# A change to a kernel

A Trainium2 kernel in raw Bass. Each change is traced through the code before it is run; then its result is given, and at the end why.

## The inputs

The reference program's inputs, by name, type and shape:

~~~text
x: float32 [2, 1024, 256]
ctx_1024: float32 [2, 77, 256]
L0_xattn_W_attn: float32 [256, 768]
L0_xattn_b_attn: float32 [768]
L0_xattn_W_proj: float32 [256, 256]
L0_xattn_b_proj: float32 [256]
L0_ffn_W_fc: float32 [1024, 256]
L0_ffn_ln_w: float32 [1024]
L0_ffn_ln_b: float32 [1024]
L0_ffn_W_proj: float32 [256, 1024]
~~~

## The kernel

This version passes the check below. Parts that the changes do not touch are left out, as marked.

~~~python
from contextlib import ExitStack
import concourse.bass as bass
from concourse import mybir
F32 = mybir.dt.float32
BF16 = mybir.dt.bfloat16
F16 = mybir.dt.float16
ALU = mybir.AluOpType
ACT = mybir.ActivationFunctionType
AX = mybir.AxisListType
B, T, D = 2, 1024, 256
MEM = 77
NH, HD = 16, 16
H = 1024
P = 128
KD = D // P
HG = 4
GB = NH // HG
NG = B * GB
S = MEM + T
KB = -(-S // P)
LAST = S - (KB - 1) * P
SP = 1104
CH = 512
NC = B * T // CH
CB = T // CH
TT = CH // P
HJ = H // P
LN_EPS = 1e-5
TERN_EPS = 1e-6
BIG = -1e30
LOWEST = -3.0e38
PAIRS = [(0, 0), (0, 1), (0, 2), (1, 0), (1, 1), (2, 0)]
KR = len(PAIRS) * HD
KM = KR + 3
BLOCKS = [[0, 3, 1, 2, 4], [0, 7, 1, 6, 2, 5, 3, 4, 8]]
STEPS = []
for _c in range(CB):
# ... lines 38 to 41 left out
NS = len(STEPS)
CEND = [max(s for s, st in enumerate(STEPS) if st[0] == c) for c in range(CB)]
DIAG = []
for _c, _j, _col, _tok, _w in STEPS:
    _a, _b = max(_tok, _j * P - MEM), min(_tok + _w, _j * P - MEM + P)
    DIAG.append((_a - _tok, _b - _a) if _b > _a else None)
NDIAG = sum(d is not None for d in DIAG)
UNITS = []
for _c in range(CB):
    _u = []
    for _i in range(_c * TT, (_c + 1) * TT):
        _n = MEM + P * (_i + 1)
        _u += [(_i, _s, _s * CH, min(CH, _n - _s * CH)) for _s in range(-(-_n // CH))]
    _u.sort(key=lambda u: u[3])
    _steps = sorted((n for n, st in enumerate(STEPS) if st[0] == _c), key=lambda n: (-STEPS[n][4], n))
    _steps.remove(CEND[_c])
    _mine = dict(zip(_steps, _u[1:])) | {CEND[_c]: _u[0]}
    UNITS += [_mine[n] for n in sorted(_mine)]
NU = len(UNITS)
assert NU == NS
UA = sum(u[0] < TT for u in UNITS)
MSLOTS = max(u[1] for u in UNITS) + 1
LOADS = len(PAIRS)
PRIME, DMA_PRIME = 1, 16
PB = 4
LAG = 2
def build(nc, x, ctx_in, w_attn, b_attn, w_proj, b_proj, w_fc, ln_w, ln_b, w_out, out):
    q_scr = nc.dram_tensor("q_scr", [NG, HG, HD, 3, T], BF16).ap()
    k_scr = nc.dram_tensor("k_scr", [NG, HG, HD, 3, SP], BF16).ap()
    v_scr = nc.dram_tensor("v_scr", [NG, KB * P, 2 * HG * HD], F32).ap()
    y_scr = nc.dram_tensor("y_scr", [B, GB, P, T], F32).ap()
    m_scr = nc.dram_tensor("m_scr", [3, HG * TT, P], BF16).ap()
# ... lines 74 to 78 left out
    with ExitStack() as es:
        def sb(name, shape, dt=F32):
            return es.enter_context(nc.sbuf_tensor(name, shape, dt))
        def sem(name):
            return es.enter_context(nc.semaphore(name))
        def sems(name, n):
            return [sem(f"{name}{i}") for i in range(n)]
        ps = es.enter_context(nc.psum_tensor("ps", [P, 8, CH], F32))
        ident = sb("ident", [P, P])
        identh = sb("identh", [P, P], BF16)
# ... lines 89 to 104 left out
        stq_m = [sb(f"stq_m{i}", [P, HG, T], BF16) for i in range(2)]
        stk_m = [sb(f"stk_m{i}", [P, HG, SP], BF16) for i in range(2)]
        stq_e = [sb(f"stq_e{i}", [P, HG, T], BF16) for i in range(2)]
        stk_e = [sb(f"stk_e{i}", [P, HG, SP], BF16) for i in range(2)]
        vst = [sb(f"vst{i}", [P, KB, HG, 2 * HD]) for i in range(2)]
        probs = [sb(f"probs{i}", [P, HG, CH]) for i in range(PB)]
        window = sb("window", [P, S], BF16)
        junk = [sb(f"junk{i}", [P, CH], BF16) for i in range(2)]
        mpart = [sb(f"mpart{i}", [P, HG, TT, MSLOTS]) for i in range(CB)]
        negm = sb("negm", [P, HG * TT])
        mres = sb("mres", [P, HG * TT])
        mparts = sb("mparts", [P, 3, HG * TT], BF16)
        mrows = sb("mrows", [3 * HG * TT, P], BF16)
# ... lines 118 to 145 left out
        def room(t, first, shape, dt=F32):
            v = t[:, :, :].rearrange("p a b -> p (a b)").bitcast(F32)
            a, b = shape
            words = a * b // (1 if dt == F32 else 2)
            v = v[:, first:first + words]
            return (v if dt == F32 else v.bitcast(dt)).rearrange("p (a b) -> p a b", b=b)
# ... lines 152 to 173 left out
        dve_w, dve_a, dve_b, pool_own = sem("dve_w"), sem("dve_a"), sem("dve_b"), sem("pool_own")
# ... lines 175 to 184 left out
        r_ready, v_full, v_ready = sem("r_ready"), sem("v_full"), sem("v_ready")
        qk_st, v_st = sems("qk_st", 2 * KD), sems("v_st", TT)
        m_ld = sems("m_ld", 2)
        e_ld = sems("e_ld", 2)
        vs_ld = sems("vs_ld", 2)
        mx_full, mx_read = sems("mx_full", 2), sems("mx_read", 2)
        mp_ready, mt_full, mr_ready = sem("mp_ready"), sem("mt_full"), sem("mr_ready")
        mr_st, mr_ld = sem("mr_st"), sem("mr_ld")
        sc_full, pr_ready, sel_ready = sems("sc_full", 2), sems("pr_ready", 2), sems("sel_ready", 2)
        pv_done = sem("pv_done")
# ... lines 195 to 198 left out
        pj_full, x2_ready, dve_x, x2c_ready = sem("pj_full"), sem("x2_ready"), sem("dve_x"), sem("x2c_ready")
# ... lines 200 to 204 left out
        XT = ps[:, 0:2, :]
        QK = [ps[:, 2, :], ps[:, 3, :], ps[:, 6, :], ps[:, 7, :]]
        VV = [ps[:, 4, 0:D], ps[:, 5, 0:D]]
        CT = ps[:, 6, 0:B * KD * MEM]
        WT = [ps[:, 6, :].bitcast(F16), ps[:, 7, :].bitcast(F16)]
        CC = [ps[:, 0, 0:D], ps[:, 1, 0:D]]
        SC = [ps[:, 0:2, :], ps[:, 2:4, :]]
        MX = [ps[:, 4, :], ps[:, 5, :]]
        ACC = ps[:, 6, :]
        MT = ps[0:3 * HG * TT, 7, 0:P // 2].bitcast(BF16)
        YT = [ps[:, 0:2, :], ps[:, 2:4, :]]
        AT, LN = ps[:, 0:2, :], ps[:, 2:4, :]
        FC = [ps[:, 4, :], ps[:, 5, :]]
        FO = ps[:, 6:8, :]
        block = es.enter_context(nc.Block())
        def not_first(n):
            return not isinstance(n, int) or n > 0
        def prime(eng, value, *signals):
            for signal in signals:
                eng.sem_inc(signal, value)
        def wait_apart(eng, signal, count):
            if not isinstance(count, int):
                count = eng.to_reg(count)
            eng.wait_ge(const_ready, 6)
            eng.wait_ge(signal, count)
        def wait_all(eng, *waits):
            waits = [(sig, count if isinstance(count, int) else eng.to_reg(count)) for sig, count in waits]
            for signal, count in waits:
                eng.wait_ge(signal, count)
        def occ(i, off):
            return i + off // 2
        @block.sync
        def _(sp):
            prime(sp, PRIME, *sc_full)
            def load_x(n):
                if not_first(n):
                    sp.wait_ge(xn_ready, TT * n)
                sp.dma_start(x_a[:, :, :], x_ch[n]).then_inc(x_ld, 16)
# ... lines 243 to 246 left out
            sp.dma_start(bqk[:, :], b_attn[0:2 * D].rearrange("(m p) -> p m", p=P),
                         allow_slow_non_contiguous=True).then_inc(qkvw_ld, 16)
            sp.dma_start(bv[:, :], b_attn[2 * D:3 * D].partition_broadcast(P)).then_inc(qkvw_ld, 16)
            sp.dma_start(raw_fc, w_fc.rearrange("(p j) d -> p j d", j=HJ)).then_inc(fc_ld, 16)
# ... lines 251 to 265 left out
            v_tiles = v_st_view[:, MEM:S].rearrange("b (c i p) g d -> b c i p g d", i=TT, p=P)
            def store_chunk(n, more):
                for m in range(2 * KD):
                    sp.wait_ge(p3_ready, 2 * KD * n + m + 1)
                    dst = (q_tiles if m < KD else k_tiles)[n // CB, n % CB, m % KD]
                    sp.dma_start(dst, parts[m][:, :, :]).then_inc(qk_st[m], 16)
                    if m == 1 and more:
                        load_x(n + 2)
                for tt in range(TT):
                    sp.wait_ge(v_ready, TT * n + tt + 1)
                    sp.dma_start(v_tiles[n // CB, n % CB, tt],
                                 vtile[:, tt, :, :].rearrange("p (g h) d -> p g (h d)", g=GB)).then_inc(v_st[tt], 16)
            def stored(chunks):
                for done in qk_st + v_st:
                    sp.wait_ge(done, 16 * chunks)
            def load_stack(q_dst, k_dst, g, done):
                for r, (qa, ka) in enumerate(PAIRS):
                    rows = slice(r * HD, (r + 1) * HD)
                    sp.dma_start(q_dst[rows, :, :], q_scr[g, :, :, qa, :].rearrange("h d t -> d h t")).then_inc(done, 16)
                    sp.dma_start(k_dst[rows, :, 0:S], k_scr[g, :, :, ka, 0:S].rearrange("h d t -> d h t"))\
                        .then_inc(done, 16)
            def load_values(v_dst, g, done):
                sp.dma_start(v_dst[:, 0:KB - 1, :, :].rearrange("p j h d -> p j (h d)"),
                             v_scr[g, 0:(KB - 1) * P, :].rearrange("(j p) d -> p j d", p=P)).then_inc(done, 16)
                sp.dma_start(v_dst[0:LAST, KB - 1, :, :].rearrange("p h d -> p (h d)"),
                             v_scr[g, (KB - 1) * P:S, :]).then_inc(done, 16)
            def copy_stack(par, loads, *before):
                wait_all(sp, *before, (m_ld[par], 16 * 2 * LOADS * loads))
                sp.dma_start(stq_e[par][0:KR, :, :], stq_m[par][0:KR, :, :]).then_inc(e_ld[par], 16)
                sp.dma_start(stk_e[par][0:KR, :, 0:S], stk_m[par][0:KR, :, 0:S]).then_inc(e_ld[par], 16)
            def place_max_rows(par, c, q):
                sp.wait_ge(mr_ready, q + 1)
                sp.dma_start(m_scr.rearrange("a r t -> (a r) t"), mrows[:, :]).then_inc(mr_st, 16)
                sp.wait_ge(mr_st, 16 * q + 16)
                sp.dma_start(stq_e[par][KR:KM, :, c * CH:(c + 1) * CH],
                             m_scr.rearrange("a (h i) t -> a h (i t)", h=HG)).then_inc(mr_ld, 16)
            with sp.Fori(0, NC - 2) as n:
                store_chunk(n, True)
# ... lines 304 to 311 left out
            load_values(vst[0], 0, vs_ld[0])
            copy_stack(0, 1)
            stored(NC)
            place_max_rows(0, 0, 0)
            def slot(i, u, more_m, more_e):
                g = 2 * i + u
                place_max_rows(u, 1, 2 * g + 1)
                if more_e:
                    copy_stack(1 - u, occ(i, u + 1) + 1, (sc_full[1], PRIME + NS * g))
                if more_m:
                    wait_all(sp, (mx_full[1], 2 * NU * (g + 1)), (e_ld[u], 16 * 2 * (i + 1)))
                    load_stack(stq_m[u], stk_m[u], g + 2, m_ld[u])
                if more_e:
                    sp.wait_ge(pv_done, PB + NS * g)
                    load_values(vst[1 - u], g + 1, vs_ld[1 - u])
                sp.wait_ge(y_ready[0], PRIME + g + 1)
                sp.dma_start(y_scr[g // GB, g % GB, :, 0:CH], ystage[0][:, :]).then_inc(y_st[0], 16)
                if more_e:
                    place_max_rows(1 - u, 0, 2 * g + 2)
                sp.wait_ge(y_ready[1], PRIME + g + 1)
                sp.dma_start(y_scr[g // GB, g % GB, :, CH:T], ystage[1][:, :]).then_inc(y_st[1], 16)
            with sp.Fori(0, NG // 2 - 1) as i:
                slot(i, 0, True, True)
# ... lines 335 to 337 left out
            for c in range(CB):
                sp.wait_ge(y_st[c], DMA_PRIME + 16 * NG)
            y_ch = y_scr.rearrange("b g p (c t) -> b c p g t", c=CB)
            def load(n):
                if not_first(n):
                    sp.wait_ge(yt_full, 2 * n)
                sp.dma_start(yraw[:, :, :], y_ch[n // CB, n % CB]).then_inc(c_ld, 16)
                if not_first(n):
                    sp.wait_ge(xb_ready, n)
                sp.dma_start(x_a[:, :, :], x_ch[n]).then_inc(x3_ld, 16)
            def store(n):
                sp.wait_ge(o_ready, TT * n + TT)
                sp.dma_start(out_ch[n], o_t[:, :, :]).then_inc(o_st, 16)
# ... lines 351 to 359 left out
        def _(pool):
# ... lines 361 to 381 left out
            def token_deviations(n):
                pool.wait_ge(ve_ready, n + 1)
                pool.tensor_tensor(rs[:, :], ve[:, :], nhalf[:, :], ALU.pow).then_inc(rs_ready, 1)
            def third_parts(n):
                for m in range(2 * KD):
                    pool.wait_ge(p2_ready, 2 * KD * n + m + 1)
                    pool.tensor_tensor(parts[m][:, 2, :], resid[m][:, :], parts[m][:, 1, :],
                                       ALU.subtract).then_inc(p3_ready, 1)
# ... lines 390 to 400 left out
            def slot(i, u):
                g = 2 * i + u
                for s, (c, j, col, tok, w) in enumerate(STEPS):
                    if DIAG[s] is None:
                        continue
                    a, dw = DIAG[s]
                    rows = P if j < KB - 1 else LAST
                    for k in range(2):
                        wait_apart(pool, pr_ready[k], PRIME + NS * g + s + 1)
                        part = probs[(NS * u + s) % PB][0:rows, 2 * k:2 * k + 2, a:a + dw]
                        pool.affine_select(out=part, in_=part, compare_op=ALU.is_ge, fill=0.0,
                                           base=tok + a + MEM - P * j, pattern=[[0, 2], [1, dw]],
                                           channel_multiplier=-1).then_inc(sel_ready[k], 1)
# ... lines 414 to 418 left out
            def with_bias(n):
                pool.wait_ge(x3_ld, 16 * n + 16)
                if not_first(n):
                    pool.wait_ge(x2_ready, 2 * n)
                pool.tensor_tensor(xb[:, :, :], x_a[:, :, :],
                                   bpr[:, :].rearrange("p (o d) -> p o d", o=1).to_broadcast([P, TT, D]),
                                   ALU.add).then_inc(xb_ready, 1)
            def deviations(n):
                pool.wait_ge(ve3, n + 1)
                pool.tensor_tensor(rs[:, :], ve[:, :], nhalf[:, :], ALU.pow).then_inc(rs3, 1)
            def hidden_deviations(n, pair):
                pool.wait_ge(ve4, 2 * n + pair + 1)
                pool.tensor_tensor(rs_h[pair][:, :], ve_h[pair][:, :], nhalf[:, 0:2], ALU.pow).then_inc(rs4, 1)
            def squares(n):
                for j in range(HG):
                    pool.wait_ge(gel_ready, HJ * n + j + 1)
                    pool.tensor_tensor(sq[0][:, j, :], gel[j], gel[j], ALU.mult).then_inc(sq_ready[0], 1)
            def with_c2(n):
                if not_first(n):
                    pool.wait_ge(o_ready, TT * n)
                pool.tensor_tensor(x2c[:, :, :], x2[:, :, :],
                                   c2[:, :].rearrange("p (o d) -> p o d", o=1).to_broadcast([P, TT, D]),
                                   ALU.add).then_inc(x2c_ready, 1)
# ... lines 442 to 455 left out
        def _(act):
# ... lines 457 to 460 left out
            def turned_chunk(n):
                act.wait_ge(xT_full, n + 1)
                if not_first(n):
                    act.wait_ge(v_full, TT * n)
                for k in range(KD):
                    act.activation(xnT[:, k, :], XT[:, k, :], ACT.Copy).then_inc(xT_evac, 1)
            def first_parts(n):
                for m in range(2 * KD):
                    act.wait_ge(qk_full, 2 * KD * n + m + 1)
                    if not_first(n):
                        act.wait_ge(qk_st[m], 16 * n)
                    act.activation(parts[m][:, 0, :], QK[m], ACT.Identity, bias=bqk[:, m:m + 1]).then_inc(p1_ready, 1)
# ... lines 473 to 489 left out
            def slot(i, u):
                g = 2 * i + u
                def save(c):
                    act.wait_ge(pv_done, PB + NS * g + CEND[c] + 1)
                    act.wait_ge(y_st[c], DMA_PRIME + 16 * g)
                    act.activation(ystage[c][:, :], ACC, ACT.Copy).then_inc(y_ready[c], 1)
                for s, (c, j, col, tok, w) in enumerate(STEPS):
                    rows = P if j < KB - 1 else LAST
                    for k in range(2):
                        act.wait_ge(sc_full[k], PRIME + NS * g + s + 1)
                        act.wait_ge(pv_done, NS * g + s + 1)
                        act.activation(probs[(NS * u + s) % PB][0:rows, 2 * k:2 * k + 2, 0:w], SC[k][0:rows, :, 0:w],
                                       ACT.Exp, scale=HD ** -0.5).then_inc(pr_ready[k], 1)
                    if s == CEND[0] + LAG:
                        save(0)
                save(1)
# ... lines 506 to 508 left out
            with act.Fori(0, NC) as n:
# ... lines 510 to 518 left out
                for j in range(HG, HJ):
                    act.wait_ge(gel_ready, HJ * n + j + 1)
                    act.activation(sq[1][:, j % HG, :], gel[j], ACT.Square).then_inc(sq_ready[1], 1)
        @block.vector
        def _(dve):
            prime(dve, DMA_PRIME, o_st)
            own = [0]
            def chain(ins, signal=dve_w):
                own[0] += 1
                ins.then_inc(signal, 1)
                dve.wait_ge(signal, own[0])
            for par in range(2):
                dve.memset(stk_e[par][KR:KM, :, :], 1.0).then_inc(ones_ready, 1)
            dve.wait_ge(ctx_ld, 16 * B)
            dve.tensor_copy(vctx[:, :, :, 0:HD], ctx_t[:, :, :].rearrange("p b (h d) -> p b h d", d=HD))\
# ... lines 534 to 538 left out
            def token_statistics(n):
                dve.wait_ge(x_ld, 16 * n + 16)
                for tt in range(TT):
                    dve.bn_stats(stats[:, tt, :], x_a[:, tt, :]).then_inc(dve_a, 1)
                wait_apart(dve, dve_a, 2 * TT * n + TT)
                for tt in range(TT):
                    dve.bn_aggr(mv[:, tt, :], stats[:, tt, :]).then_inc(dve_a, 1)
                dve.wait_ge(dve_a, 2 * TT * n + 2 * TT)
                dve.tensor_scalar(ve[:, :], mv[:, :, 1], LN_EPS, None, ALU.add).then_inc(ve_ready, 1)
            def normalise_tokens(n):
                dve.wait_ge(rs_ready, n + 1)
                if not_first(n):
                    dve.wait_ge(xT_full, n)
                for tt in range(TT):
                    dve.tensor_scalar(xn[:, tt, :], x_a[:, tt, :], mv[:, tt, 0:1], rs[:, tt:tt + 1],
                                      ALU.subtract, ALU.mult).then_inc(xn_ready, 1)
            def second_parts(n, tiles):
                for m in tiles:
                    dve.wait_ge(p1_ready, 2 * KD * n + m + 1)
                    if not_first(n):
                        dve.wait_ge(p3_ready, 2 * KD * (n - 1) + m + 1)
                    dve.scalar_tensor_tensor(resid[m][:, :], QK[m], bqk[:, m:m + 1], parts[m][:, 0, :],
                                             ALU.add, ALU.subtract).then_inc(r_ready, 1)
                    dve.wait_ge(r_ready, 2 * KD * n + m + 1)
                    dve.tensor_copy(parts[m][:, 1, :], resid[m][:, :]).then_inc(p2_ready, 1)
            def value_tiles(n):
                for tt in range(TT):
                    dve.wait_ge(v_full, TT * n + tt + 1)
                    if not_first(n):
                        dve.wait_ge(v_st[tt], 16 * n)
                    dve.tensor_tensor(vtile[:, tt, :, 0:HD], VV[tt % 2].rearrange("p (h d) -> p h d", d=HD),
                                      bv[:, :].rearrange("p (h d) -> p h d", d=HD), ALU.add).then_inc(v_ready, 1)
            def absolute_sums():
                dve.wait_ge(fc_ld, 16)
                dve.tensor_reduce(gam[:, 0:1], raw_fc, AX.XY, ALU.add, apply_absolute_value=True).then_inc(abs_ready, 1)
                dve.wait_ge(wo_ld, 16)
                dve.tensor_reduce(gam[:, 1:2], raw_out, AX.XY, ALU.add, apply_absolute_value=True)\
                    .then_inc(abs_ready, 1)
            def ternarise():
                dve.wait_ge(gam_full, 1)
                chain(dve.tensor_scalar(gam[:, 2:4], VV[0][:, 0:2], TERN_EPS, 0.5, ALU.add, ALU.mult))
                chain(dve.tensor_scalar(gam[:, 4:6], gam[:, 2:4], -1.0, None, ALU.mult))
                for which, (raw, dst) in enumerate(((raw_fc, tern_fcv), (raw_out, tern_outv))):
                    r2 = raw.rearrange("p a b -> p (a b)")
                    chain(dve.tensor_scalar(tern_a, r2, gam[:, 4 + which:5 + which], None, ALU.is_lt))
                    dve.scalar_tensor_tensor(dst.rearrange("p a b -> p (a b)"), r2, gam[:, 2 + which:3 + which],
                                             tern_a, ALU.is_gt, ALU.subtract).then_inc(tern_ready, 1)
                    dve.wait_ge(tern_ready, which + 1)
            token_statistics(0)
            normalise_tokens(0)
# ... lines 589 to 605 left out
            def unit(G, nu):
                qi, slot_, key, w = UNITS[nu]
                c, ti = qi // TT, qi % TT
                start = S - (MEM + P * (qi + 1)) + key
                for h in range(HG):
                    use = 2 * NU * G + 2 * nu + h // 2
                    wait_apart(dve, mx_full[h % 2], use + 1)
                    dve.tensor_tensor_reduce(junk[h % 2][:, 0:w], MX[h % 2][:, 0:w], window[:, start:start + w], 1.0, LOWEST,
                                             ALU.add, ALU.max, mpart[c][:, h, ti, slot_:slot_ + 1])\
                        .then_inc(mx_read[h % 2], 1)
            def split_max(G, c):
                q = CB * G + c
                done = 2 * NU * G + 2 * (UA if c == 0 else NU)
                dve.wait_ge(mx_read[0], done)
                dve.wait_ge(mx_read[1], done)
                dve.tensor_reduce(negm[:, :], mpart[c][:, :, :, :], AX.X, ALU.max, negate=True).then_inc(dve_b, 1)
                dve.wait_ge(dve_b, 4 * q + 1)
                dve.wait_ge(mt_full, q)
                dve.tensor_copy(mparts[:, 0, :], negm[:, :]).then_inc(dve_b, 1)
                dve.wait_ge(dve_b, 4 * q + 2)
                dve.tensor_tensor(mres[:, :], negm[:, :], mparts[:, 0, :], ALU.subtract).then_inc(dve_b, 1)
                dve.wait_ge(dve_b, 4 * q + 3)
                dve.tensor_copy(mparts[:, 1, :], mres[:, :]).then_inc(dve_b, 1)
                dve.wait_ge(dve_b, 4 * q + 4)
                dve.tensor_tensor(mparts[:, 2, :], mres[:, :], mparts[:, 1, :], ALU.subtract).then_inc(mp_ready, 1)
            def rows_out(q):
                dve.wait_ge(mt_full, q + 1)
                dve.wait_ge(mr_st, 16 * q)
                dve.tensor_copy(mrows[:, :], MT).then_inc(mr_ready, 1)
            def max_pass(G, first_rows):
                for nu in range(NU):
                    unit(G, nu)
                    if nu == 0 and first_rows is not None:
                        rows_out(first_rows)
                    if nu == UA - 1:
                        split_max(G, 0)
                    if nu == UA + 1:
                        rows_out(CB * G)
                split_max(G, 1)
            dve.wait_ge(const_ready, 6)
            dve.wait_ge(ones_ready, 6)
            max_pass(0, None)
            with dve.Fori(0, NG // 2 - 1) as i:
                for u in range(2):
                    max_pass(2 * i + u + 1, CB * (2 * i + u) + 1)
            max_pass(NG - 1, CB * (NG - 2) + 1)
            rows_out(CB * (NG - 1) + 1)
            def normalise(n):
                for pair in range(2):
                    tiles = slice(2 * pair, 2 * pair + 2)
                    dve.wait_ge(yt_full, 2 * n + pair + 1)
                    y4 = YT[pair].rearrange("p t (h r) -> p (t h) r", r=2 * HD)
                    dve.reciprocal(rden[pair][:, :], y4[:, :, HD]).then_inc(dve_y, 1)
                    dve.wait_ge(dve_y, 2 * n + pair + 1)
                    dve.tensor_tensor(yn[:, tiles, :].rearrange("p t (h d) -> p (t h) d", d=HD), y4[:, :, 0:HD],
                                      rden[pair][:, :].rearrange("p (h o) -> p h o", o=1).to_broadcast([P, 2 * NH, HD]),
                                      ALU.mult).then_inc(yn_ready, 1)
            def second_norm(n):
# ... lines 664 to 666 left out
                for pair in range(2):
                    tiles = slice(2 * pair, 2 * pair + 2)
                    dve.wait_ge(pj_full, 2 * n + pair + 1)
                    dve.tensor_tensor(x2[:, tiles, :], FC[pair].rearrange("p (t d) -> p t d", d=D), xb[:, tiles, :],
                                      ALU.add).then_inc(x2_ready, 1)
                    dve.wait_ge(x2_ready, 2 * n + pair + 1)
                    for tt in range(2 * pair, 2 * pair + 2):
                        dve.bn_stats(stats[:, tt, :], x2[:, tt, :]).then_inc(dve_x, 1)
                wait_apart(dve, dve_x, 2 * TT * n + TT)
                for tt in range(TT):
                    dve.bn_aggr(mv[:, tt, :], stats[:, tt, :]).then_inc(dve_x, 1)
                dve.wait_ge(dve_x, 2 * TT * n + 2 * TT)
                dve.tensor_scalar(ve[:, :], mv[:, :, 1], LN_EPS, None, ALU.add).then_inc(ve3, 1)
                dve.wait_ge(rs3, n + 1)
                for tt in range(TT):
                    dve.tensor_scalar(xn[:, tt, :], x2[:, tt, :], mv[:, tt, 0:1], rs[:, tt:tt + 1],
                                      ALU.subtract, ALU.mult).then_inc(xn3, 1)
            def low_parts(n):
                for k in range(KD):
                    dve.wait_ge(hi_ready, KD * n + k + 1)
                    dve.tensor_tensor(lo[:, k, :], LN[:, k, :], hi[:, k, :], ALU.subtract).then_inc(lo_ready, 1)
            def sum_squares(n, half):
                dve.wait_ge(sq_ready[half], HG * n + HG)
                dve.tensor_reduce((ssq, ssq2)[half][:, :], sq[half][:, :, :].rearrange("p j t -> p t j"), AX.X,
                                  ALU.add).then_inc(ssq_ready, 1)
            def finish(n, pair):
                if pair == 0:
# ... lines 694 to 700 left out
                dve.scalar_tensor_tensor(t1[:, 0, :], c1[:, :], moments[pair][:, 0, 0:1], FO[:, 0, 0:D],
                                         ALU.mult, ALU.add).then_inc(dve_e, 1)
                dve.wait_ge(dve_e, own_base + 2)
                dve.scalar_tensor_tensor(ve_h[pair][:, :], moments[pair][:, :, 1], LN_EPS, msq[pair][:, :],
# ... lines 705 to 731 left out
        def _(pe):
# ... lines 733 to 741 left out
            def turn_chunk(n):
                for tt in range(TT):
                    pe.wait_ge(xn_ready, TT * n + tt + 1)
                    for k in range(KD):
                        ins = pe.transpose(XT[:, k, tt * P:(tt + 1) * P], xn[:, tt, k * P:(k + 1) * P], ident[:, :])
                ins.then_inc(xT_full, 1)
            def queries_keys(n):
                pe.wait_ge(xT_evac, KD * n + KD)
                for m in range(2 * KD):
                    if not_first(n):
                        pe.wait_ge(r_ready, 2 * KD * (n - 1) + m + 1)
                    for k in range(KD):
                        ins = pe.matmul(QK[m], wqkv[:, k, m * P:(m + 1) * P], xnT[:, k, :],
                                        start=(k == 0), stop=(k == KD - 1))
                    ins.then_inc(qk_full, 1)
            def values(n, tiles):
                for tt in tiles:
                    if not_first(n) or tt >= 2:
                        pe.wait_ge(v_ready, TT * n + tt - 1)
                    for k in range(KD):
                        ins = pe.matmul(VV[tt % 2], xnT[:, k, tt * P:(tt + 1) * P], wqkv[:, k, 2 * D:3 * D],
                                        start=(k == 0), stop=(k == KD - 1))
                    ins.then_inc(v_full, 1)
            def turn_weights():
                for r in range(2 * KD):
                    k = r % KD
                    pe.wait_ge(tern_ready, 1 + (r >= KD))
                    if r < 2:
                        pe.wait_ge(r_ready, 2 * KD)
                    else:
                        pe.wait_ge(wt_read, r - 1)
                    for j in range(HJ):
                        src = tern_fcv[:, j, k * P:(k + 1) * P] if r < KD else tern_outv[:, k, j:H:HJ]
                        ins = pe.transpose(WT[r % 2][:, j * P:(j + 1) * P], src, identt[:, :])
                    ins.then_inc(wt_full, 1)
            def fold_norm():
                pe.wait_ge(w2_ready, 2)
                for which in range(2):
                    for j in range(HJ):
                        lhs, rhs = (ones[:, :], w2[:, j, 0:D]) if which == 0 else (lnb_wide[:, j, :], wT[:, j, :])
                        ins = pe.matmul(CC[which], lhs, rhs, start=(j == 0), stop=(j == HJ - 1))
                    ins.then_inc(cc_full, 1)
# ... lines 784 to 786 left out
            pe.wait_ge(abs_ready, 2)
            pe.matmul(VV[0][:, 0:2], mean_w[:, :], gam[:, 0:2], start=True, stop=True).then_inc(gam_full, 1)
            turn_weights()
            values(0, range(TT))
# ... lines 791 to 794 left out
                turn_chunk(n + 1)
            queries_keys(NC - 1)
            values(NC - 1, range(TT))
            def max_heads(G, par, nu, heads):
                qi, slot_, key, w = UNITS[nu]
                for h in heads:
                    use = 2 * NU * G + 2 * nu + h // 2
                    pe.wait_ge(mx_read[h % 2], use)
                    ins = pe.matmul(MX[h % 2][:, 0:w], stq_m[par][0:KR, h, qi * P:(qi + 1) * P],
                                    stk_m[par][0:KR, h, key:key + w], start=True, stop=True)
                    ins.then_inc(mx_full[h % 2], 1)
            def turn_rows(q):
                pe.wait_ge(mr_ready, q)
                wait_apart(pe, mp_ready, q + 1)
                pe.transpose(MT, mparts[:, :, :].rearrange("p a r -> p (a r)"), identh[:, :]).then_inc(mt_full, 1)
            def slot(i, u, more):
                g = 2 * i + u
                pe.wait_ge(e_ld[u], 16 * 2 * (i + 1))
                pe.wait_ge(vs_ld[u], 16 * 2 * (i + 1))
                if more:
                    pe.wait_ge(m_ld[1 - u], 16 * 2 * LOADS * (occ(i, u + 1) + 1))
                def pv(s):
                    c, j, col, tok, w = STEPS[s]
                    rows = P if j < KB - 1 else LAST
                    if j == 0:
                        pe.wait_ge(y_ready[1 - c], PRIME + g + c)
                    for h in range(HG):
                        if h % 2 == 0:
                            if DIAG[s] is None:
                                pe.wait_ge(pr_ready[h // 2], PRIME + NS * g + s + 1)
                            else:
                                done = sum(d is not None for d in DIAG[:s + 1])
                                pe.wait_ge(sel_ready[h // 2], NDIAG * g + done)
                        ins = pe.matmul(ACC[32 * h:32 * h + 32, col:col + w], vst[u][0:rows, j, h, :],
                                        probs[(NS * u + s) % PB][0:rows, h, 0:w], start=(j == 0),
                                        stop=(s == CEND[c]), skip_group_check=True)
                    ins.then_inc(pv_done, 1)
                for s, (c, j, col, tok, w) in enumerate(STEPS):
                    rows = P if j < KB - 1 else LAST
                    if j == 0:
                        pe.wait_ge(mr_ld, 16 * (CB * g + c + 1))
                    for k in range(2):
                        pe.wait_ge(pr_ready[k], PRIME + NS * g + s)
                        for h in (2 * k, 2 * k + 1):
                            ins = pe.matmul(SC[k][0:rows, h % 2, 0:w], stk_e[u][0:KM, h, j * P:j * P + rows],
                                            stq_e[u][0:KM, h, tok:tok + w], start=True, stop=True)
                        ins.then_inc(sc_full[k], 1)
                        if k == 1 and s >= LAG:
                            pv(s - LAG)
                        if more:
                            max_heads(g + 1, 1 - u, s, (2 * k, 2 * k + 1))
                    if s == 0:
                        turn_rows(CB * g + 1)
                    if s == UA + 1 and more:
                        turn_rows(CB * g + 2)
                for s in range(NS - LAG, NS):
                    pv(s)
            pe.wait_ge(m_ld[0], 16 * 2 * LOADS)
            pe.wait_ge(v_ready, TT * NC)
            for nu in range(NU):
                max_heads(0, 0, nu, range(HG))
                if nu == UA + 1:
                    turn_rows(0)
                if nu == UA + 2:
                    fold_norm()
            pe.wait_ge(cc_read, 2)
# ... lines 861 to 866 left out
            pe.wait_ge(late_ld, 32)
            pe.wait_ge(y_ready[1], PRIME + NG)
            def turn_attention(n):
                pe.wait_ge(c_ld, 16 * n + 16)
                if not_first(n):
                    pe.wait_ge(lo_ready, KD * n)
                for tt in range(TT):
                    for gg in range(GB):
                        ins = pe.transpose(YT[tt // 2][:, tt % 2, gg * P:(gg + 1) * P],
                                           yraw[:, gg, tt * P:(tt + 1) * P], ident[:, :])
                    if tt % 2 == 1:
                        ins.then_inc(yt_full, 1)
            def turn_features(n):
                for tt in range(TT):
                    if tt % 2 == 0:
                        pe.wait_ge(yn_ready, 2 * n + tt // 2 + 1)
                    for k in range(KD):
                        ins = pe.transpose(AT[:, k, tt * P:(tt + 1) * P], yn[:, tt, k * P:(k + 1) * P], ident[:, :])
                ins.then_inc(at_full, 1)
            def project(n):
                pe.wait_ge(ynT_ready, KD * n + KD)
                if not_first(n):
                    pe.wait_ge(gel_ready, HJ * n)
                for tt in range(TT):
                    for k in range(KD):
                        ins = pe.matmul(FC[tt // 2][:, (tt % 2) * D:(tt % 2 + 1) * D], ynT[:, k, tt * P:(tt + 1) * P],
                                        wpr[:, k, :], start=(k == 0), stop=(k == KD - 1), skip_group_check=True)
                    if tt % 2 == 1:
                        ins.then_inc(pj_full, 1)
            def turn_norm(n):
                for tt in range(TT):
                    pe.wait_ge(xn3, TT * n + tt + 1)
                    for k in range(KD):
                        ins = pe.transpose(LN[:, k, tt * P:(tt + 1) * P], xn[:, tt, k * P:(k + 1) * P], ident[:, :])
                ins.then_inc(ln_full, 1)
            def hidden(n):
                pe.wait_ge(hi_ready, KD * n + KD)
                pe.wait_ge(lo_ready, KD * n + KD)
                for j in range(HJ):
                    if j >= 2:
                        pe.wait_ge(gel_ready, HJ * n + j - 1)
                    for k in range(KD):
                        for part in (hi, lo):
                            ins = pe.matmul(FC[j % 2], fcT[:, k, j, :], part[:, k, :],
                                            start=(k == 0 and part is hi), stop=(k == KD - 1 and part is lo))
                    ins.then_inc(fc_full, 1)
            def second(n, tt):
                if tt == 0:
                    pe.wait_ge(gel_ready, HJ * n + HJ)
                if tt % 2 == 0:
                    pe.wait_ge(fo_read, PRIME + 2 * n + tt // 2)
                for j in range(HJ):
                    pe.matmul(FO[:, tt % 2, 0:D + 1], gel[j][:, tt * P:(tt + 1) * P], w2[:, j, 0:D + 1],
                              start=(j == 0), stop=(j == HJ - 1), skip_group_check=True)
            def mean_squares(n, pair):
                if pair == 0:
                    pe.wait_ge(ssq_ready, 2 * n + 2)
                for t in range(2):
                    tt = 2 * pair + t
                    for half, part in enumerate((ssq, ssq2)):
                        ins = pe.matmul(FO[:, t, D + 1:D + 2], part[:, tt * P:(tt + 1) * P], w2[:, 0, D:D + 1],
                                        start=False, stop=(half == 1), skip_group_check=True)
                ins.then_inc(fo_full, 1)
# ... lines 930 to 950 left out
_INS = ["x", "ctx_1024", "L0_xattn_W_attn", "L0_xattn_b_attn", "L0_xattn_W_proj", "L0_xattn_b_proj",
        "L0_ffn_W_fc", "L0_ffn_ln_w", "L0_ffn_ln_b", "L0_ffn_W_proj"]
def kernel(**inputs):
# ... lines 954 to 959 left out
    for name in _INS:
        a = _np.ascontiguousarray(inputs[name])
        arrays[f"in_{name}"] = a
        args.append(nc.dram_tensor(f"in_{name}", a.shape, _mybir.dt.from_np(a.dtype), kind="ExternalInput").ap())
    args.append(nc.dram_tensor("out_0", (B, T, D), F32, kind="ExternalOutput").ap())
# ... lines 965 to 968 left out
~~~

## The check

Each version is built for the chip and then run in the instruction-level simulator with its race detector on. The run must end, and the outputs must be finite and agree with the reference within bounds. A version can fail by a data race, a semaphore race, a deadlock, NaN or inf, wrong values, a read of memory that it has not written, or a refusal by the build. The simulator fills memory that was never written with NaN and refuses most reads of bytes that still belong to an earlier tile.

## Change 1, to the kernel above

~~~diff
--- before.py
+++ after.py
@@ -52,16 +52,22 @@
     for _i in range(_c * TT, (_c + 1) * TT):
         _n = MEM + P * (_i + 1)
         _u += [(_i, _s, _s * CH, min(CH, _n - _s * CH)) for _s in range(-(-_n // CH))]
-    _u.sort(key=lambda u: u[3])
+    _u.sort(key=lambda u: -u[3])
     _steps = sorted((n for n, st in enumerate(STEPS) if st[0] == _c), key=lambda n: (-STEPS[n][4], n))
-    _steps.remove(CEND[_c])
-    _mine = dict(zip(_steps, _u[1:])) | {CEND[_c]: _u[0]}
+    _mine = dict(zip(_steps, _u))
     UNITS += [_mine[n] for n in sorted(_mine)]
 NU = len(UNITS)
 assert NU == NS
 UA = sum(u[0] < TT for u in UNITS)
 MSLOTS = max(u[1] for u in UNITS) + 1
 LOADS = len(PAIRS)
+MXB = 3
+ROWS_AT = (0, UA + 1)
+ITEMS = HG * NU + 2
+def item(nu, h):
+    return HG * nu + h + sum(nu > at for at in ROWS_AT)
+def rows_item(which):
+    return HG * (ROWS_AT[which] + 1) + which
 PRIME, DMA_PRIME = 1, 16
 PB = 4
 LAG = 2
@@ -109,7 +115,7 @@
         vst = [sb(f"vst{i}", [P, KB, HG, 2 * HD]) for i in range(2)]
         probs = [sb(f"probs{i}", [P, HG, CH]) for i in range(PB)]
         window = sb("window", [P, S], BF16)
-        junk = [sb(f"junk{i}", [P, CH], BF16) for i in range(2)]
+        junk = [sb(f"junk{i}", [P, CH], BF16) for i in range(MXB)]
         mpart = [sb(f"mpart{i}", [P, HG, TT, MSLOTS]) for i in range(CB)]
         negm = sb("negm", [P, HG * TT])
         mres = sb("mres", [P, HG * TT])
@@ -187,8 +193,7 @@
         m_ld = sems("m_ld", 2)
         e_ld = sems("e_ld", 2)
         vs_ld = sems("vs_ld", 2)
-        mx_full, mx_read = sems("mx_full", 2), sems("mx_read", 2)
-        mp_ready, mt_full, mr_ready = sem("mp_ready"), sem("mt_full"), sem("mr_ready")
+        mx_full, mx_read, mp_ready = sem("mx_full"), sem("mx_read"), sem("mp_ready")
         mr_st, mr_ld = sem("mr_st"), sem("mr_ld")
         sc_full, pr_ready, sel_ready = sems("sc_full", 2), sems("pr_ready", 2), sems("sel_ready", 2)
         pv_done = sem("pv_done")
@@ -209,9 +214,9 @@
         WT = [ps[:, 6, :].bitcast(F16), ps[:, 7, :].bitcast(F16)]
         CC = [ps[:, 0, 0:D], ps[:, 1, 0:D]]
         SC = [ps[:, 0:2, :], ps[:, 2:4, :]]
-        MX = [ps[:, 4, :], ps[:, 5, :]]
+        MX = [ps[:, b, :] for b in (4, 5, 7)]
         ACC = ps[:, 6, :]
-        MT = ps[0:3 * HG * TT, 7, 0:P // 2].bitcast(BF16)
+        MT = [mx[0:3 * HG * TT, 0:P // 2].bitcast(BF16) for mx in MX]
         YT = [ps[:, 0:2, :], ps[:, 2:4, :]]
         AT, LN = ps[:, 0:2, :], ps[:, 2:4, :]
         FC = [ps[:, 4, :], ps[:, 5, :]]
@@ -222,11 +227,24 @@
         def prime(eng, value, *signals):
             for signal in signals:
                 eng.sem_inc(signal, value)
-        def wait_apart(eng, signal, count):
-            if not isinstance(count, int):
-                count = eng.to_reg(count)
+        def wait_apart(eng, *waits):
+            waits = [(signal, count if isinstance(count, int) else eng.to_reg(count)) for signal, count in waits]
             eng.wait_ge(const_ready, 6)
-            eng.wait_ge(signal, count)
+            for signal, count in waits:
+                eng.wait_ge(signal, count)
+        def items_before(g, local):
+            if isinstance(g, int) and g == -1 and local <= rows_item(0):
+                return local
+            if isinstance(g, int) and g == NG - 1:
+                local -= HG * (ROWS_AT[0] + 1)
+            return ITEMS * (g + 1) + local - 1
+        def bank_free(g, local):
+            earlier = local - MXB
+            if earlier >= 0:
+                return items_before(g, earlier) + 1
+            if isinstance(g, int) and g == -1:
+                return 0
+            return items_before(g - 1, max(k for k in range(ITEMS) if k % MXB == local % MXB)) + 1
         def wait_all(eng, *waits):
             waits = [(sig, count if isinstance(count, int) else eng.to_reg(count)) for sig, count in waits]
             for signal, count in waits:
@@ -293,8 +311,8 @@
                 wait_all(sp, *before, (m_ld[par], 16 * 2 * LOADS * loads))
                 sp.dma_start(stq_e[par][0:KR, :, :], stq_m[par][0:KR, :, :]).then_inc(e_ld[par], 16)
                 sp.dma_start(stk_e[par][0:KR, :, 0:S], stk_m[par][0:KR, :, 0:S]).then_inc(e_ld[par], 16)
-            def place_max_rows(par, c, q):
-                sp.wait_ge(mr_ready, q + 1)
+            def place_max_rows(par, c, q, g):
+                sp.wait_ge(mx_read, items_before(g, rows_item(1 - c)) + 1)
                 sp.dma_start(m_scr.rearrange("a r t -> (a r) t"), mrows[:, :]).then_inc(mr_st, 16)
                 sp.wait_ge(mr_st, 16 * q + 16)
                 sp.dma_start(stq_e[par][KR:KM, :, c * CH:(c + 1) * CH],
@@ -312,14 +330,14 @@
             load_values(vst[0], 0, vs_ld[0])
             copy_stack(0, 1)
             stored(NC)
-            place_max_rows(0, 0, 0)
+            place_max_rows(0, 0, 0, -1)
             def slot(i, u, more_m, more_e):
                 g = 2 * i + u
-                place_max_rows(u, 1, 2 * g + 1)
+                place_max_rows(u, 1, 2 * g + 1, g)
                 if more_e:
                     copy_stack(1 - u, occ(i, u + 1) + 1, (sc_full[1], PRIME + NS * g))
                 if more_m:
-                    wait_all(sp, (mx_full[1], 2 * NU * (g + 1)), (e_ld[u], 16 * 2 * (i + 1)))
+                    wait_all(sp, (mx_full, items_before(g, 0)), (e_ld[u], 16 * 2 * (i + 1)))
                     load_stack(stq_m[u], stk_m[u], g + 2, m_ld[u])
                 if more_e:
                     sp.wait_ge(pv_done, PB + NS * g)
@@ -327,7 +345,7 @@
                 sp.wait_ge(y_ready[0], PRIME + g + 1)
                 sp.dma_start(y_scr[g // GB, g % GB, :, 0:CH], ystage[0][:, :]).then_inc(y_st[0], 16)
                 if more_e:
-                    place_max_rows(1 - u, 0, 2 * g + 2)
+                    place_max_rows(1 - u, 0, 2 * g + 2, g)
                 sp.wait_ge(y_ready[1], PRIME + g + 1)
                 sp.dma_start(y_scr[g // GB, g % GB, :, CH:T], ystage[1][:, :]).then_inc(y_st[1], 16)
             with sp.Fori(0, NG // 2 - 1) as i:
@@ -406,7 +424,7 @@
                     a, dw = DIAG[s]
                     rows = P if j < KB - 1 else LAST
                     for k in range(2):
-                        wait_apart(pool, pr_ready[k], PRIME + NS * g + s + 1)
+                        wait_apart(pool, (pr_ready[k], PRIME + NS * g + s + 1))
                         part = probs[(NS * u + s) % PB][0:rows, 2 * k:2 * k + 2, a:a + dw]
                         pool.affine_select(out=part, in_=part, compare_op=ALU.is_ge, fill=0.0,
                                            base=tok + a + MEM - P * j, pattern=[[0, 2], [1, dw]],
@@ -540,7 +558,7 @@
                 dve.wait_ge(x_ld, 16 * n + 16)
                 for tt in range(TT):
                     dve.bn_stats(stats[:, tt, :], x_a[:, tt, :]).then_inc(dve_a, 1)
-                wait_apart(dve, dve_a, 2 * TT * n + TT)
+                wait_apart(dve, (dve_a, 2 * TT * n + TT))
                 for tt in range(TT):
                     dve.bn_aggr(mv[:, tt, :], stats[:, tt, :]).then_inc(dve_a, 1)
                 dve.wait_ge(dve_a, 2 * TT * n + 2 * TT)
@@ -608,19 +626,16 @@
                 c, ti = qi // TT, qi % TT
                 start = S - (MEM + P * (qi + 1)) + key
                 for h in range(HG):
-                    use = 2 * NU * G + 2 * nu + h // 2
-                    wait_apart(dve, mx_full[h % 2], use + 1)
-                    dve.tensor_tensor_reduce(junk[h % 2][:, 0:w], MX[h % 2][:, 0:w], window[:, start:start + w], 1.0, LOWEST,
-                                             ALU.add, ALU.max, mpart[c][:, h, ti, slot_:slot_ + 1])\
-                        .then_inc(mx_read[h % 2], 1)
+                    local = item(nu, h)
+                    wait_apart(dve, (mx_full, items_before(G - 1, local) + 1))
+                    dve.tensor_tensor_reduce(junk[local % MXB][:, 0:w], MX[local % MXB][:, 0:w], window[:, start:start + w],
+                                             1.0, LOWEST, ALU.add, ALU.max, mpart[c][:, h, ti, slot_:slot_ + 1])\
+                        .then_inc(mx_read, 1)
             def split_max(G, c):
                 q = CB * G + c
-                done = 2 * NU * G + 2 * (UA if c == 0 else NU)
-                dve.wait_ge(mx_read[0], done)
-                dve.wait_ge(mx_read[1], done)
+                dve.wait_ge(mx_read, items_before(G - 1, item((UA if c == 0 else NU) - 1, HG - 1)) + 1)
                 dve.tensor_reduce(negm[:, :], mpart[c][:, :, :, :], AX.X, ALU.max, negate=True).then_inc(dve_b, 1)
                 dve.wait_ge(dve_b, 4 * q + 1)
-                dve.wait_ge(mt_full, q)
                 dve.tensor_copy(mparts[:, 0, :], negm[:, :]).then_inc(dve_b, 1)
                 dve.wait_ge(dve_b, 4 * q + 2)
                 dve.tensor_tensor(mres[:, :], negm[:, :], mparts[:, 0, :], ALU.subtract).then_inc(dve_b, 1)
@@ -628,19 +643,20 @@
                 dve.tensor_copy(mparts[:, 1, :], mres[:, :]).then_inc(dve_b, 1)
                 dve.wait_ge(dve_b, 4 * q + 4)
                 dve.tensor_tensor(mparts[:, 2, :], mres[:, :], mparts[:, 1, :], ALU.subtract).then_inc(mp_ready, 1)
-            def rows_out(q):
-                dve.wait_ge(mt_full, q + 1)
-                dve.wait_ge(mr_st, 16 * q)
-                dve.tensor_copy(mrows[:, :], MT).then_inc(mr_ready, 1)
+            def rows_out(q, which, g):
+                dve.wait_ge(mx_full, items_before(g, rows_item(which)) + 1)
+                if not_first(q):
+                    dve.wait_ge(mr_st, 16 * q)
+                dve.tensor_copy(mrows[:, :], MT[rows_item(which) % MXB]).then_inc(mx_read, 1)
             def max_pass(G, first_rows):
                 for nu in range(NU):
                     unit(G, nu)
-                    if nu == 0 and first_rows is not None:
-                        rows_out(first_rows)
+                    if nu == ROWS_AT[0] and first_rows is not None:
+                        rows_out(first_rows, 0, G - 1)
                     if nu == UA - 1:
                         split_max(G, 0)
-                    if nu == UA + 1:
-                        rows_out(CB * G)
+                    if nu == ROWS_AT[1]:
+                        rows_out(CB * G, 1, G - 1)
                 split_max(G, 1)
             dve.wait_ge(const_ready, 6)
             dve.wait_ge(ones_ready, 6)
@@ -649,7 +665,7 @@
                 for u in range(2):
                     max_pass(2 * i + u + 1, CB * (2 * i + u) + 1)
             max_pass(NG - 1, CB * (NG - 2) + 1)
-            rows_out(CB * (NG - 1) + 1)
+            rows_out(CB * (NG - 1) + 1, 0, NG - 1)
             def normalise(n):
                 for pair in range(2):
                     tiles = slice(2 * pair, 2 * pair + 2)
@@ -672,7 +688,7 @@
                     dve.wait_ge(x2_ready, 2 * n + pair + 1)
                     for tt in range(2 * pair, 2 * pair + 2):
                         dve.bn_stats(stats[:, tt, :], x2[:, tt, :]).then_inc(dve_x, 1)
-                wait_apart(dve, dve_x, 2 * TT * n + TT)
+                wait_apart(dve, (dve_x, 2 * TT * n + TT))
                 for tt in range(TT):
                     dve.bn_aggr(mv[:, tt, :], stats[:, tt, :]).then_inc(dve_x, 1)
                 dve.wait_ge(dve_x, 2 * TT * n + 2 * TT)
@@ -795,18 +811,21 @@
                 turn_chunk(n + 1)
             queries_keys(NC - 1)
             values(NC - 1, range(TT))
-            def max_heads(G, par, nu, heads):
+            def bank_wait(g, local):
+                free = bank_free(g, local)
+                if not_first(free):
+                    pe.wait_ge(mx_read, free)
+            def max_head(G, par, nu, h):
                 qi, slot_, key, w = UNITS[nu]
-                for h in heads:
-                    use = 2 * NU * G + 2 * nu + h // 2
-                    pe.wait_ge(mx_read[h % 2], use)
-                    ins = pe.matmul(MX[h % 2][:, 0:w], stq_m[par][0:KR, h, qi * P:(qi + 1) * P],
-                                    stk_m[par][0:KR, h, key:key + w], start=True, stop=True)
-                    ins.then_inc(mx_full[h % 2], 1)
-            def turn_rows(q):
-                pe.wait_ge(mr_ready, q)
-                wait_apart(pe, mp_ready, q + 1)
-                pe.transpose(MT, mparts[:, :, :].rearrange("p a r -> p (a r)"), identh[:, :]).then_inc(mt_full, 1)
+                local = item(nu, h)
+                bank_wait(G - 1, local)
+                pe.matmul(MX[local % MXB][:, 0:w], stq_m[par][0:KR, h, qi * P:(qi + 1) * P],
+                          stk_m[par][0:KR, h, key:key + w], start=True, stop=True).then_inc(mx_full, 1)
+            def turn_rows(q, which, g):
+                local = rows_item(which)
+                wait_apart(pe, (mx_read, bank_free(g, local)), (mp_ready, q + 1))
+                pe.transpose(MT[local % MXB], mparts[:, :, :].rearrange("p a r -> p (a r)"), identh[:, :])\
+                    .then_inc(mx_full, 1)
             def slot(i, u, more):
                 g = 2 * i + u
                 pe.wait_ge(e_ld[u], 16 * 2 * (i + 1))
@@ -833,28 +852,33 @@
                     rows = P if j < KB - 1 else LAST
                     if j == 0:
                         pe.wait_ge(mr_ld, 16 * (CB * g + c + 1))
+                    if more:
+                        max_head(g + 1, 1 - u, s, 0)
                     for k in range(2):
                         pe.wait_ge(pr_ready[k], PRIME + NS * g + s)
                         for h in (2 * k, 2 * k + 1):
                             ins = pe.matmul(SC[k][0:rows, h % 2, 0:w], stk_e[u][0:KM, h, j * P:j * P + rows],
                                             stq_e[u][0:KM, h, tok:tok + w], start=True, stop=True)
+                            if h == 2 and more:
+                                max_head(g + 1, 1 - u, s, 2)
                         ins.then_inc(sc_full[k], 1)
-                        if k == 1 and s >= LAG:
-                            pv(s - LAG)
                         if more:
-                            max_heads(g + 1, 1 - u, s, (2 * k, 2 * k + 1))
-                    if s == 0:
-                        turn_rows(CB * g + 1)
-                    if s == UA + 1 and more:
-                        turn_rows(CB * g + 2)
+                            max_head(g + 1, 1 - u, s, 2 * k + 1)
+                    if s >= LAG:
+                        pv(s - LAG)
+                    if s == ROWS_AT[0]:
+                        turn_rows(CB * g + 1, 0, g)
+                    if s == ROWS_AT[1] and more:
+                        turn_rows(CB * g + 2, 1, g)
                 for s in range(NS - LAG, NS):
                     pv(s)
             pe.wait_ge(m_ld[0], 16 * 2 * LOADS)
             pe.wait_ge(v_ready, TT * NC)
             for nu in range(NU):
-                max_heads(0, 0, nu, range(HG))
-                if nu == UA + 1:
-                    turn_rows(0)
+                for h in range(HG):
+                    max_head(0, 0, nu, h)
+                if nu == ROWS_AT[1]:
+                    turn_rows(0, 1, -1)
                 if nu == UA + 2:
                     fold_norm()
             pe.wait_ge(cc_read, 2)
~~~

### Trace

1. The hunks, in order.
 - UNITS: sort reversed and zipped directly; new `MXB = 3`, `ROWS_AT`, `ITEMS`, `item`, `rows_item`.
 - `junk`: two tiles become three.
 - `mx_full`, `mx_read`: one semaphore each; `mt_full`, `mr_ready` removed.
 - `MX` on banks 4, 5, 7; `MT` a view of each of them.
 - `wait_apart` takes pairs; new `items_before`, `bank_free`.
 - sp: `place_max_rows` waits on `mx_read`, `load_stack` on `mx_full`.
 - pool: call form only.
 - dve: `unit`, `split_max`, `rows_out`, two `wait_apart` call forms.
 - pe: `max_head`, `turn_rows`, slot order (pv after the heads), first pass.

2. UNITS. Chunk 0 has key counts 205, 333, 461, 589, so 1+1+1+2 = 5 units; chunk 1 has 717, 845, 973, 1101, so 2+2+2+3 = 9. BLOCKS has lengths 5 and 9, and `assert NU == NS` holds in the passing code, so the zip drops nothing. NU = 14, UA = 5. Slot, key and width travel inside each tuple; only the order changes, and chunk 0 units stay first.

3. Item numbers. ROWS_AT = (0, 6), ITEMS = 58. `item(0,h)` = 0..3, `rows_item(0)` = 4, `item(1,0)` = 5, `item(6,3)` = 28, `rows_item(1)` = 29, `item(7,0)` = 30, `item(13,3)` = 57. Every number from 0 to 57 is used once.
 PE order in a slot step: head 0; SC h=0,1; head 1; SC h=2; head 2; SC h=3; head 3; pv; then the rows item at s = 0 or 6. DVE order: `unit` heads 0..3, then `rows_out` at nu = 0 or 6. The two sequences agree.

4. Counts before an item. First pass (g = -1) lacks item 4: items 0..3 have 0..3 before them; item 5 has 5-1 = 4; item 57 has 56. The pass holds 57. For g = 0, item 0: 58-1 = 57. Middle, g = 3, item 29: 58·4+28 = 260; by hand 57+3·58+29 = 260. Last, g = 7: the rows item gives 58·8+(4-4)-1 = 463, and 57+7·58 = 463. The final increment makes 464, which sp's last `place_max_rows` awaits.

5. Bank release. Bank is local % 3, so the preceding user is local-3. In the first pass, item 7 calls `items_before(-1, 4)+1` = 5: item 4 does not exist. Could 5 wait for something not issued? The fifth read is item 5, issued before 7, so the wait is merely stricter than item 1 needs.
 Across passes, items 0, 1, 2 follow 57, 55, 56 by the `max(...)` expression: at g = 0 the thresholds are 57, 55, 56, right in each case. For the last rows item, bank index 1, `bank_free(7,4)` = `items_before(7,1)+1` = 464-3-1+1 = 461. The last user of that bank is item 55 of g = 6, whose read makes 58·7+55 = 461. Exact.

6. Semaphore mixing. Does one `mx_full` let a different increment satisfy a wait? Only PE matmuls and transposes increment it, and the Trainium skill's TensorE page says MATMULs complete in program order. Only DVE increments `mx_read`, on a queue that the PSUM page calls strict FIFO. Each threshold has a single producer.

7. Removed `mt_full` wait in `split_max`. It kept the write of `mparts` for q behind the transpose of q-1. In pass G, `split_max(G,0)` (q = 2G, nu = 4) follows `rows_out` of 2G-1 at nu = 0; `split_max(G,1)` follows `rows_out` of 2G at nu = 6. `rows_out` waits `mx_full` for that very transpose, so DVE is already behind it. In pass 0 there is no earlier transpose. The `mx_read` thresholds are sound too: for G = 0, c = 0, `items_before(-1,20)+1` = 20, the reads of five units.

8. Removed `mr_ready`. The store of `mrows` now waits `mx_read` up to the rows item, the increment on the copy into `mrows`. For q = 0: `items_before(-1,29)+1` = 29 = 28 heads + 1. The old `pe.wait_ge(mr_ready, q)` protected MT; `bank_free` does that now. Overwriting `mrows` is held by `mr_st >= 16*q`. Overwriting `m_scr` needs the preceding load done: PE passes `mr_ld` before the transpose at s = 0 and again at s = 5 before s = 6, and sp's wait stands behind that transpose.

9. `junk`. Two writes to one junk tile are three items apart or more. The later waits `mx_full` for its own matmul, which PE issued after `mx_read` of item local-3, same index. Ordered, also across passes (57 to 0). The extra tile costs 1 KiB per partition; the total cannot be formed from the printed lines.

10. `load_stack` waits `mx_full >= items_before(g,0)` = 58(g+1)-1, all of pass G = g, the readers of `stq_m[u]`. Covered.

11. Deadlock. PE may now stall on `mx_read` between SC matmuls. DVE inside a pass waits only for `mx_full` and `mr_st`. At s = 0 PE waits `mp_ready >= 2g+2`, set by `split_max(g,1)`, before DVE touches pass g+1. `rows_out(2g+2)` needs the store of 2g+1, which sp issues first in its slot after `rows_out(2g+1)`; PE already needed that at s = 5. At s = 6, `turn_rows` needs `split_max` after unit 4, all of whose heads are issued. pv(4) at s = 6 still precedes pv(5), which waits for `save(0)`. ACT's exp of step s needs pv(s-4), issued at PE step s-2. No cycle.

12. PSUM bank 7 as a head bank. During slots its other users are absent: SC holds 0 to 3, ACC holds 6. At the end FO takes it, after `yn_ready` and `gel_ready` chains that follow DVE's last reads. FC (4, 5) follows `ynT_ready`, likewise later.
 At the start, bank 7 was `QK[3]`. Formerly its first reuse waited `mp_ready >= 1`; now item 2 of pass 0 has `bank_free` = 0 and no bank wait. Are the last reads of `QK[3]` (ACT's first part, DVE's residual for chunk 3) over? PE stands behind `pe.wait_ge(v_ready, TT * NC)` = 16. `second_parts` waits `r_ready` itself, which follows `p1_ready`; so if `second_parts(NC-1, ...)` precedes `value_tiles(NC-1)` on DVE, the sixteenth `v_ready` covers both reads. The calls lie in left-out lines 589 to 605. PE issues `queries_keys(NC-1)` before `values(NC-1, ...)`, which fits that order without proving it. `WT[1]`, also on bank 7, is far earlier and its place is unchanged.

13. Operands. `MT[b]` is 48 partitions by 64 words viewed as 128 bf16, as before: an even, word-aligned transpose output. `MT[1]` (bank 5, item 4) and `MT[2]` (bank 7, item 29) are written and read under the same index, 4 % 3 = 1 and 29 % 3 = 2. Heads use `start=True`, so no stale written bit matters. `not_first(free)` skips zeros only. Every printed caller of `wait_apart` has the new pair form; callers in left-out lines are not visible.

14. Weighing. Counts, banks, releases and removed waits agree with hand counts for the first, middle and last pass. The riskiest new access is item 2 of pass 0 writing bank 7 over `QK[3]`; the line closing it is `pe.wait_ge(v_ready, TT * NC)`, subject to the unseen DVE order. If that order were reversed, a data race would come first. The forecast is a pass.

Verdict before the run: it passes the check (chance of passing: 76 in 100).

### Result

The version passed the check.

## Why change 1 passed

A near version failed with a data race:

~~~text
PsumBankConflict: PSUM bank conflict (core 0): PE WRITE(ps) and the earlier DVE READ(ps) both use PSUM bank 4, partitions 0-31, and nothing orders them: the earlier instruction is DVE instruction #114 and engine PE is only synchronized with DVE instructions through #113.
[cut]
~~~

From that version to this one:

~~~diff
--- before.py
+++ after.py
@@ -116,5 +116,5 @@
         probs = [sb(f"probs{i}", [P, HG, CH]) for i in range(PB)]
         window = sb("window", [P, S], BF16)
-        junk = [sb(f"junk{i}", [P, CH], BF16) for i in range(2)]
+        junk = [sb(f"junk{i}", [P, CH], BF16) for i in range(MXB)]
         mpart = [sb(f"mpart{i}", [P, HG, TT, MSLOTS]) for i in range(CB)]
         negm = sb("negm", [P, HG * TT])
@@ -234,4 +234,8 @@
                 eng.wait_ge(signal, count)
         def items_before(g, local):
+            if isinstance(g, int) and g == -1 and local <= rows_item(0):
+                return local
+            if isinstance(g, int) and g == NG - 1:
+                local -= HG * (ROWS_AT[0] + 1)
             return ITEMS * (g + 1) + local - 1
         def bank_free(g, local):
@@ -239,4 +243,6 @@
             if earlier >= 0:
                 return items_before(g, earlier) + 1
+            if isinstance(g, int) and g == -1:
+                return 0
             return items_before(g - 1, max(k for k in range(ITEMS) if k % MXB == local % MXB)) + 1
         def wait_all(eng, *waits):
@@ -623,5 +629,5 @@
                     local = item(nu, h)
                     wait_apart(dve, (mx_full, items_before(G - 1, local) + 1))
-                    dve.tensor_tensor_reduce(junk[h % 2][:, 0:w], MX[local % MXB][:, 0:w], window[:, start:start + w],
+                    dve.tensor_tensor_reduce(junk[local % MXB][:, 0:w], MX[local % MXB][:, 0:w], window[:, start:start + w],
                                              1.0, LOWEST, ALU.add, ALU.max, mpart[c][:, h, ti, slot_:slot_ + 1])\
                         .then_inc(mx_read, 1)
@@ -808,5 +814,5 @@
             def bank_wait(g, local):
                 free = bank_free(g, local)
-                if not isinstance(free, int) or free > 0:
+                if not_first(free):
                     pe.wait_ge(mx_read, free)
             def max_head(G, par, nu, h):
~~~

The rule, from the code, is that `mx_full` and `mx_read` are single running counts, so every threshold must be at least the true number of items up to and including the one awaited, and no higher than the count that can be reached by then. The easiest place to break it is the first pass, which lacks item 4. There `items_before(-1, local)` must be `local` for items 0 to 3 and `local - 1` from item 5. The line `if isinstance(g, int) and g == -1 and local <= rows_item(0): return local` does this.

The near version returned `ITEMS * (g + 1) + local - 1` everywhere. For item 0 that is -1, so DVE waited for `mx_full` at 0 and could read bank 4 at once. PE's item 3, also bank 4, got `bank_free` 0 and skipped its wait; item 6 waited for 3 reads where 4 are needed. The message names PE writing bank 4 with an earlier DVE read one instruction beyond its synchronisation. It does not name the items; the pair is likely item 0's early read against item 0's own matmul, since PE first waits for `m_ld[0]`. The passing line gives thresholds 1, 1 and 4.

The last rows item would have been counted 467 before it instead of 463, a wait that nothing could meet (not run).

The trace in hindsight. Steps 4 and 5 decided it: the counts 0 to 3 for items 0 to 3, 4 for item 5, 463 and 461 all recount correctly, and the near run failed in the first-pass count.

Step 11 is false in "DVE inside a pass waits only for `mx_full` and `mr_st`": `unit` also waits `const_ready`, and `split_max` waits `mx_read` and `dve_b`. DVE has already passed `dve.wait_ge(const_ready, 6)` before the first pass, and the last two are DVE's own earlier increments, so its conclusion stands.

Step 9 is false in "Two writes to one junk tile are three items apart or more": 58 is not a multiple of 3, so item 57 and item 0 of the next pass are neighbours and both use index 0. The wait for the read of item 57 in `bank_free` still orders them.

Step 7's "In pass 0 there is no earlier transpose" holds only for `split_max(0, 0)`; `split_max(0, 1)` comes after the transpose for q = 0 and stands behind its `rows_out`.

Step 12 rested on the unseen DVE order of `second_parts` and `value_tiles`, step 13 on unseen `wait_apart` callers, and step 9 formed no space total. The pass settles all three for the simulator and the build; it proves nothing further about the chip.

To carry over. When several semaphores are merged into one running count, recount each threshold by hand for the pass that lacks an item and for the last one. An early count one too low frees a bank or lets a read start too soon.
